# Reordering the adjacency turns, edge splitting and GRU-gate products across TensorE, ScalarE and VectorE in the per-graph pipeline step

A Trainium2 kernel in raw Bass, reviewed for correctness before it was run.

## The reference

~~~python
import numpy as np
import jax
import jax.numpy as jnp
def _softmax(x, axis=-1):
    return jax.nn.softmax(x, axis=axis)
def _gelu(x):
    return jax.nn.gelu(x, approximate=True)
def _silu(x):
    return jax.nn.silu(x)
def _sigmoid(x):
    return jax.nn.sigmoid(x)
def _layernorm(x, axis=-1, eps=1e-05):
    m = jnp.mean(x, axis=axis, keepdims=True)
    v = jnp.var(x, axis=axis, keepdims=True)
    return (x - m) / jnp.sqrt(v + eps)
def _scatter_add(tgt, idx, src, axis=0):
    return tgt.at[idx].add(src)
def _segment_sum(src, seg, n):
    return jax.ops.segment_sum(src, seg, n)
kernel_name = 'mk_adj_ffn_d2_adj_r2_ed9d74'
def setup_inputs(seed: int=0):
    np.random.seed(seed)
    _w = jnp.asarray
    def _rec_inputs():
        import jax
        import jax.numpy as jnp
        _gk = jax.random.key(seed)
        x = -0.0002928 + 1 * jax.random.normal(jax.random.fold_in(_gk, 1), (16, 512, 128), jnp.float32)
        _a = jax.random.bernoulli(jax.random.fold_in(_gk, 2), 0.03125, (16, 512, 512))
        _a = jnp.logical_or(_a, jnp.swapaxes(_a, -1, -2))
        _a = jnp.logical_or(_a, jnp.eye(512, dtype=bool))
        _af = _a.astype(jnp.float32)
        _af = _af * jax.random.uniform(jax.random.fold_in(_gk, 3), (16, 512, 512), jnp.float32, 0.05, 1)
        adj = _af
        return (x, adj)
    x, adj = _rec_inputs()
    def _L0_gnn_setup():
        import jax, jax.numpy as jnp
        import numpy as np
        B, N, F_IN, F_OUT = (8, 1024, 128, 128)
        key = jax.random.key(seed)
        k1, k2, k3, k4 = jax.random.split(key, 4)
        node_features = jax.random.normal(k1, (B, N, F_IN), dtype=jnp.float32)
        adj_matrix = jax.random.uniform(k2, (B, N, N), dtype=jnp.float32)
        lim = 1.0 / np.sqrt(F_IN)
        W = jax.random.uniform(k3, (F_OUT, F_IN), minval=-lim, maxval=lim, dtype=jnp.float32)
        b = jax.random.uniform(k4, (F_OUT,), minval=-lim, maxval=lim, dtype=jnp.float32)
        return {'node_features': node_features, 'adj_matrix': adj_matrix, 'W': W, 'b': b}
    _L0_gnn_all = _L0_gnn_setup()
    _L0_gnn_in = {k: v for k, v in _L0_gnn_all.items() if k in ('W', 'b')}
    del _L0_gnn_all
    def _L0_ffn_setup():
        import jax, jax.numpy as jnp
        import numpy as np
        IN_CH = 128
        OUT_CH = 128
        key = jax.random.key(seed)
        kx, kw, kb = jax.random.split(key, 3)
        x = jax.random.normal(kx, (8, 2048, IN_CH), dtype=jnp.float32)
        bound = 1.0 / np.sqrt(IN_CH)
        weight = jax.random.uniform(kw, (OUT_CH, IN_CH), dtype=jnp.float32, minval=-bound, maxval=bound)
        bias = jax.random.uniform(kb, (OUT_CH,), dtype=jnp.float32, minval=-bound, maxval=bound)
        return {'x': x, 'weight': weight, 'bias': bias}
    _L0_ffn_all = _L0_ffn_setup()
    _L0_ffn_in = {k: v for k, v in _L0_ffn_all.items() if k in ('weight', 'bias')}
    del _L0_ffn_all
    def _L1_gnn_setup():
        import jax, jax.numpy as jnp
        import numpy as np
        from jax import lax
        DIM = 128
        EPS = 1e-05
        def _bn(h, g, b, m, v):
            scale = g / jnp.sqrt(v + EPS)
            return h * scale[None, :, None] + (b - m * scale)[None, :, None]
        def _conv1d(h, w, pad):
            return lax.conv_general_dilated(h, w, window_strides=(1,), padding=[(pad, pad)], dimension_numbers=('NCH', 'OIH', 'NCH'))
        key = jax.random.key(seed)
        ks = jax.random.split(key, 16)
        bs, n, d = (16, 1024, DIM)
        s = 0.05
        return {'x': jax.random.normal(ks[0], (bs, n, d), jnp.float32), 'mask': jnp.ones((bs, n, n), jnp.float32), 'w_se': jax.random.normal(ks[1], (3, d), jnp.float32) * s, 'b_se': jnp.zeros((3,), jnp.float32), 'conv1_w': jax.random.normal(ks[2], (d, d, 1), jnp.float32) * s, 'bn1_g': jnp.ones((d,), jnp.float32), 'bn1_b': jnp.zeros((d,), jnp.float32), 'bn1_m': jnp.zeros((d,), jnp.float32), 'bn1_v': jnp.ones((d,), jnp.float32), 'conv2_w': jax.random.normal(ks[3], (d, d, 17), jnp.float32) * s, 'bn2_g': jnp.ones((d,), jnp.float32), 'bn2_b': jnp.zeros((d,), jnp.float32), 'bn2_m': jnp.zeros((d,), jnp.float32), 'bn2_v': jnp.ones((d,), jnp.float32), 'w_msg': jax.random.normal(ks[4], (d, d), jnp.float32) * s, 'b_msg': jnp.zeros((d,), jnp.float32), 'w_ih': jax.random.normal(ks[5], (3 * d, 2 * d), jnp.float32) * s, 'b_ih': jnp.zeros((3 * d,), jnp.float32), 'w_hh': jax.random.normal(ks[6], (3 * d, d), jnp.float32) * s, 'b_hh': jnp.zeros((3 * d,), jnp.float32)}
    _L1_gnn_all = _L1_gnn_setup()
    _L1_gnn_in = {k: v for k, v in _L1_gnn_all.items() if k in ('w_se', 'b_se', 'conv1_w', 'bn1_g', 'bn1_b', 'bn1_m', 'bn1_v', 'conv2_w', 'bn2_g', 'bn2_b', 'bn2_m', 'bn2_v', 'w_msg', 'b_msg', 'w_ih', 'b_ih', 'w_hh', 'b_hh')}
    del _L1_gnn_all
    def _L1_ffn_setup():
        import jax, jax.numpy as jnp
        import numpy as np
        C = 128
        EPS = 1e-05
        N_ITERS = 30
        def _layernorm(x, w, bias):
            mu = jnp.mean(x, axis=-1, keepdims=True)
            var = jnp.mean(jnp.square(x - mu), axis=-1, keepdims=True)
            return (x - mu) * jax.lax.rsqrt(var + EPS) * w + bias
        key = jax.random.key(seed)
        kx, kw, kb, klw, klb = jax.random.split(key, 5)
        x = jax.random.normal(kx, (8, 1024, C), dtype=jnp.float32)
        bound = 1.0 / np.sqrt(C)
        W = jax.random.uniform(kw, (C, C), minval=-bound, maxval=bound, dtype=jnp.float32)
        b = jax.random.uniform(kb, (C,), minval=-bound, maxval=bound, dtype=jnp.float32)
        ln_w = jnp.ones((C,), dtype=jnp.float32)
        ln_b = jnp.zeros((C,), dtype=jnp.float32)
        return {'x': x, 'ln_w': ln_w, 'ln_b': ln_b, 'W': W, 'b': b}
    _L1_ffn_all = _L1_ffn_setup()
    _L1_ffn_in = {k: v for k, v in _L1_ffn_all.items() if k in ('ln_w', 'ln_b', 'W', 'b')}
    del _L1_ffn_all
    return {'x': x, 'adj': adj, 'L0_gnn_W': _L0_gnn_in['W'], 'L0_gnn_b': _L0_gnn_in['b'], 'L0_ffn_weight': _L0_ffn_in['weight'], 'L0_ffn_bias': _L0_ffn_in['bias'], 'L1_gnn_w_se': _L1_gnn_in['w_se'], 'L1_gnn_b_se': _L1_gnn_in['b_se'], 'L1_gnn_conv1_w': _L1_gnn_in['conv1_w'], 'L1_gnn_bn1_g': _L1_gnn_in['bn1_g'], 'L1_gnn_bn1_b': _L1_gnn_in['bn1_b'], 'L1_gnn_bn1_m': _L1_gnn_in['bn1_m'], 'L1_gnn_bn1_v': _L1_gnn_in['bn1_v'], 'L1_gnn_conv2_w': _L1_gnn_in['conv2_w'], 'L1_gnn_bn2_g': _L1_gnn_in['bn2_g'], 'L1_gnn_bn2_b': _L1_gnn_in['bn2_b'], 'L1_gnn_bn2_m': _L1_gnn_in['bn2_m'], 'L1_gnn_bn2_v': _L1_gnn_in['bn2_v'], 'L1_gnn_w_msg': _L1_gnn_in['w_msg'], 'L1_gnn_b_msg': _L1_gnn_in['b_msg'], 'L1_gnn_w_ih': _L1_gnn_in['w_ih'], 'L1_gnn_b_ih': _L1_gnn_in['b_ih'], 'L1_gnn_w_hh': _L1_gnn_in['w_hh'], 'L1_gnn_b_hh': _L1_gnn_in['b_hh'], 'L1_ffn_ln_w': _L1_ffn_in['ln_w'], 'L1_ffn_ln_b': _L1_ffn_in['ln_b'], 'L1_ffn_W': _L1_ffn_in['W'], 'L1_ffn_b': _L1_ffn_in['b']}
def reference(x, adj, L0_gnn_W, L0_gnn_b, L0_ffn_weight, L0_ffn_bias, L1_gnn_w_se, L1_gnn_b_se, L1_gnn_conv1_w, L1_gnn_bn1_g, L1_gnn_bn1_b, L1_gnn_bn1_m, L1_gnn_bn1_v, L1_gnn_conv2_w, L1_gnn_bn2_g, L1_gnn_bn2_b, L1_gnn_bn2_m, L1_gnn_bn2_v, L1_gnn_w_msg, L1_gnn_b_msg, L1_gnn_w_ih, L1_gnn_b_ih, L1_gnn_w_hh, L1_gnn_b_hh, L1_ffn_ln_w, L1_ffn_ln_b, L1_ffn_W, L1_ffn_b):
    import jax
    import jax.numpy as jnp
    def _L0_gnn_ref(node_features, adj_matrix, W, b):
        import jax, jax.numpy as jnp
        import numpy as np
        B, N, F_IN, F_OUT = (8, 1024, 128, 128)
        degree = jnp.sum(adj_matrix, axis=-1)
        d_inv_sqrt = jnp.power(degree, -0.5)
        d_inv_sqrt = jnp.where(jnp.isinf(d_inv_sqrt), 0.0, d_inv_sqrt)
        norm_adj = adj_matrix * d_inv_sqrt[:, :, None] * d_inv_sqrt[:, None, :]
        transformed = jnp.einsum('bnf,of->bno', node_features, W) + b
        output = jnp.einsum('bnm,bmo->bno', norm_adj, transformed)
        return jax.nn.relu(output)
    def _L0_ffn_ref(x, weight, bias):
        import jax, jax.numpy as jnp
        import numpy as np
        IN_CH = 128
        OUT_CH = 128
        return jnp.einsum('bsi,oi->bso', x, weight) + bias
    def _L1_gnn_ref(x, mask, w_se, b_se, conv1_w, bn1_g, bn1_b, bn1_m, bn1_v, conv2_w, bn2_g, bn2_b, bn2_m, bn2_v, w_msg, b_msg, w_ih, b_ih, w_hh, b_hh):
        import jax, jax.numpy as jnp
        import numpy as np
        from jax import lax
        DIM = 128
        EPS = 1e-05
        def _bn(h, g, b, m, v):
            scale = g / jnp.sqrt(v + EPS)
            return h * scale[None, :, None] + (b - m * scale)[None, :, None]
        def _conv1d(h, w, pad):
            return lax.conv_general_dilated(h, w, window_strides=(1,), padding=[(pad, pad)], dimension_numbers=('NCH', 'OIH', 'NCH'))
        d = x.shape[-1]
        xc = jnp.transpose(x, (0, 2, 1))
        h = _bn(_conv1d(xc, conv1_w, 0), bn1_g, bn1_b, bn1_m, bn1_v)
        h = jax.nn.relu(h)
        h = _bn(_conv1d(h, conv2_w, 8), bn2_g, bn2_b, bn2_m, bn2_v)
        x_conv = jnp.transpose(jax.nn.relu(h + xc), (0, 2, 1))
        s = x @ w_se.T + b_se
        sq = jnp.sum(s * s, axis=-1)
        dist = sq[:, :, None] + sq[:, None, :] - 2.0 * jnp.einsum('bnd,bmd->bnm', s, s)
        A = jnp.exp(-dist) * mask
        msg = jax.nn.relu(x @ w_msg.T + b_msg)
        x_nmp = jnp.einsum('bnm,bmd->bnd', A, msg)
        x_in = jnp.concatenate([x_conv, x_nmp], axis=-1)
        gi = x_in @ w_ih.T + b_ih
        gh = x @ w_hh.T + b_hh
        gi_r, gi_z, gi_n = (gi[..., :d], gi[..., d:2 * d], gi[..., 2 * d:])
        gh_r, gh_z, gh_n = (gh[..., :d], gh[..., d:2 * d], gh[..., 2 * d:])
        r = jax.nn.sigmoid(gi_r + gh_r)
        z = jax.nn.sigmoid(gi_z + gh_z)
        nn_ = jnp.tanh(gi_n + r * gh_n)
        return (1.0 - z) * nn_ + z * x
    def _L1_ffn_ref(x, ln_w, ln_b, W, b):
        import jax, jax.numpy as jnp
        import numpy as np
        C = 128
        EPS = 1e-05
        N_ITERS = 30
        def _layernorm(x, w, bias):
            mu = jnp.mean(x, axis=-1, keepdims=True)
            var = jnp.mean(jnp.square(x - mu), axis=-1, keepdims=True)
            return (x - mu) * jax.lax.rsqrt(var + EPS) * w + bias
        def step(h, _):
            h = h + 0.01 * jnp.tanh(h)
            h = h * jax.nn.sigmoid(h)
            h = _layernorm(h, ln_w, ln_b)
            h = jnp.einsum('bsc,dc->bsd', h, W) + b
            return (h, None)
        x, _ = jax.lax.scan(step, x, None, length=N_ITERS)
        return x
    x = x + _L0_gnn_ref(_layernorm(x, axis=-1), adj, L0_gnn_W, L0_gnn_b)
    x = x + _L0_ffn_ref(_layernorm(x, axis=-1), L0_ffn_weight, L0_ffn_bias)
    x = x + _L1_gnn_ref(_layernorm(x, axis=-1), adj, L1_gnn_w_se, L1_gnn_b_se, L1_gnn_conv1_w, L1_gnn_bn1_g, L1_gnn_bn1_b, L1_gnn_bn1_m, L1_gnn_bn1_v, L1_gnn_conv2_w, L1_gnn_bn2_g, L1_gnn_bn2_b, L1_gnn_bn2_m, L1_gnn_bn2_v, L1_gnn_w_msg, L1_gnn_b_msg, L1_gnn_w_ih, L1_gnn_b_ih, L1_gnn_w_hh, L1_gnn_b_hh)
    x = x + _L1_ffn_ref(_layernorm(x, axis=-1), L1_ffn_ln_w, L1_ffn_ln_b, L1_ffn_W, L1_ffn_b)
    return x
_drawn_inputs = setup_inputs
def setup_inputs(seed=0):
    import zlib
    import numpy as np
    out = dict(_drawn_inputs(seed))
    spreads = {'L1_gnn_b_se': (0.0, 0.8),
     'L1_gnn_bn1_g': (1.0, 0.2),
     'L1_gnn_bn1_b': (0.0, 0.309),
     'L1_gnn_bn1_m': (0.0, 0.282),
     'L1_gnn_bn1_v': (1.0, 0.6),
     'L1_gnn_bn2_g': (1.0, 0.2),
     'L1_gnn_bn2_b': (0.0, 0.525),
     'L1_gnn_bn2_m': (0.0, 0.435),
     'L1_gnn_bn2_v': (1.0, 0.6),
     'L1_gnn_b_msg': (0.0, 0.1),
     'L1_gnn_b_ih': (0.0, 0.1),
     'L1_gnn_b_hh': (0.0, 0.273),
     'L1_ffn_ln_w': (1.0, 0.2),
     'L1_ffn_ln_b': (0.0, 0.1)}
    factors = {}
    for name, (base, spread) in spreads.items():
        noise = np.random.default_rng([zlib.crc32(name.encode()), seed]).standard_normal(out[name].shape)
        drawn = base * np.exp(spread * noise) if base else spread * noise
        out[name] = jnp.asarray(drawn.astype(out[name].dtype))
    for name, factor in factors.items():
        out[name] = (out[name] * factor).astype(out[name].dtype)
    return out
~~~

## The kernel before

This version passed the check below.

Parts that the change does not touch are left out, as marked.

~~~python
from contextlib import ExitStack
import concourse.bass as bass
from concourse import mybir
F32 = mybir.dt.float32
BF16 = mybir.dt.bfloat16
F32R = mybir.dt.float32r
I32 = mybir.dt.int32
ALU = mybir.AluOpType
ACT = mybir.ActivationFunctionType
AX_X = mybir.AxisListType.X
P = 128
B, N, C = 16, 512, 128
NT = N // P
TAPS = 17
HALO = TAPS // 2
PHASE = N // 2 + HALO
EDGE = HALO // 2 - 1
INNER = N // 2 + 1
EPS = 1e-5
ITERS = 30
STEP = 0.01
GT = 8
GROUPS = B * NT // GT
GN = GT * P
NSE = 3
QUAD = 32
KD = 3 * QUAD + 3 * NSE
KB = 2 * QUAD + 1
LAG_S = 1
LAG_M = 4
LAG_P = 5
LAG_T = 6
PAIR = 2 * GT
LAG_ROOT = 3
BY_POWER = 4
LINKS = 7
EARLY = 7
SEED_SLOPE = -0.5
SEED = 1593424000.0 - 2.0 ** 31
# ... lines 40 to 42 left out
LESS = [3.0 * share * share for share in (SHARE_0, SHARE_1, SHARE_2)]
# ... lines 44 to 54 left out
def build(nc, x, adj, w0, b0, wf, bf, w_se, b_se, conv1_w, bn1, conv2_w, bn2, w_msg, b_msg,
          w_ih, b_ih, w_hh, b_hh, ln_w, ln_b, w1, b1, out):
    with ExitStack() as ctx:
        def sb(name, shape, dt=F32):
            return ctx.enter_context(nc.sbuf_tensor(name, shape, dt))
        def sem(name):
            return ctx.enter_context(nc.semaphore(name))
# ... lines 62 to 74 left out
        def sba(name, shape, dt=F32):
            return phase_a.enter_context(nc.sbuf_tensor(name, shape, dt))
        def split(name, shape):
            return sba(name + "_h", shape, F32R), sba(name + "_l", shape, F32R)
        with ExitStack() as under:
            work = under.enter_context(nc.sbuf_tensor("work", [P, 20 * N], F32))
# ... lines 81 to 91 left out
        NSPLIT = TAPS + 10
# ... lines 93 to 127 left out
        with ExitStack() as under:
            emb_f = [[under.enter_context(nc.sbuf_tensor(f"emb_f{w}{k}", [KD, N], F32)) for k in range(2)] for w in range(2)]
            msg_tok = under.enter_context(nc.sbuf_tensor("msg_tok", [P, NT, C], F32))
# ... lines 131 to 135 left out
        with ExitStack() as under:
            n_act = under.enter_context(nc.sbuf_tensor("n_act", [P, N], F32))
# ... lines 138 to 146 left out
        psum = ctx.enter_context(nc.psum_tensor("psum", [P, 8, N], F32))
        bank = [psum[:, i, :] for i in range(8)]
        TURN_A, TURN_B, TURN_X, TOK, CONV, CHAN, DIST_A, DIST_B = range(8)
# ... lines 150 to 152 left out
        VAR = 2
        GUESS = [(1, 3), (0, 4)]
# ... lines 155 to 272 left out
        EMB_BIAS = [(1, 0, 1.0), (1, 2, 1.0), (3, 2, 1.0), (5, 0, 2.0), (5, 1, 1.0), (7, 1, 1.0)]
        EMB_CONST = [(0, 0, 1.0), (0, 2, 1.0), (1, 1, -1.0), (2, 2, 1.0), (3, 0, 1.0), (3, 1, 1.0),
                     (4, 0, 2.0), (4, 1, 1.0), (5, 2, -1.0), (6, 1, 1.0), (7, 0, 1.0), (7, 2, 1.0)]
        NSMALL = len(small) + 4
# ... lines 277 to 282 left out
        NWEIGHTS = len(weights)
        FILLS = 8
        SUM_FILLS = 2
# ... lines 286 to 374 left out
        def _(pool):
# ... lines 376 to 401 left out
            def edges(b, p, mt):
                pool.wait_ge(s_exp, 4 * b + mt + 1)
                pool.tensor_tensor(edge[:, mt, :], edge[:, mt, :], adj_t[p][:, mt, :], ALU.mult).then_inc(s_edge_p, 1)
            def edge_low(b, mt):
                pool.wait_ge(s_edge_hi_p, 2 * b + mt // 2 + 1)
                pool.tensor_tensor(edge_l[:, mt, :], edge[:, mt, :], edge_h[:, mt, :].bitcast(F32),
# ... lines 408 to 510 left out
        def _(pe):
# ... lines 512 to 528 left out
            def turn_weights(first, last):
                for f in range(first, last):
                    wait(pe, s_wlow, f - 3)
                    for i in range(4 if f < FILLS - 1 else 3):
# ... lines 533 to 538 left out
                        elif k < NSPLIT:
                            src = nat[:, k - TAPS + N_IH, :]
                        else:
                            src, rows = nat[0:NSE, N_SE, :], NSE
                        m = pe.transpose(bank[CONV + f % 4][:, C * i:C * i + rows], src, ident[0:rows, 0:rows])
                    m.then_inc(s_wturn, 1)
            def turn_sums():
                for k in range(SUM_FILLS):
                    pe.wait_ge(s_sums, k + 1)
                    if k == 0:
                        pe.wait_ge(s_wlow, FILLS - 1)
                    else:
                        pe.wait_ge(s_whigh, FILLS)
                    for i in range(4):
                        m = pe.transpose(bank[DIST_A + k][:, C * i:C * i + C], sum_nat[k][:, i, :], ident[:])
                    m.then_inc(s_wturn, 1)
            def w(j):
                return wt[0][:, j, :], wt[1][:, j, :]
            def product(dst, lhs, rhs, start=True, stop=True):
                pe.matmul(dst, lhs[0], rhs[0], start=start, stop=False)
                pe.matmul(dst, lhs[0], rhs[1], start=False, stop=False)
# ... lines 560 to 571 left out
            def aggregate(q, first, last):
                for mt in range(first, last):
                    m = pe.matmul(bank[TURN_B], xs[:, mt, :], adj_t[q][:, mt, :], start=(mt == 0), stop=(mt == NT - 1))
                return m
            def adj_turn(d, p, mt):
                if mt >= 2:
                    pe.wait_ge(s_adjt_even if mt == 2 else s_adjt_odd, 2 * d + 1)
                bk = bank[TURN_A if mt % 2 == 0 else TURN_B]
                for t in range(NT):
                    m = pe.transpose(bk[:, P * t:P * t + P], adj_in[p][:, t, P * mt:P * mt + P], ident[:])
                m.then_inc(s_adj_turned, 1)
            def step(b, p, c, d):
                q = 1 - p
                l1 = exists(b)
                l0 = c is not None
                def turn_adjacency(first, last):
                    if first == 0:
                        pe.wait_ge(s_in[p], loaded(d, p))
# ... lines 590 to 593 left out
                def common():
                    if isinstance(b, int) and b == 0:
                        pe.wait_ge(s_wlow, FILLS - 1 + SUM_FILLS)
                    pe.wait_ge(s_h1_lo, b + 1)
                    for i in range(HALO + 1):
                        weight = (wsum[0][:, i, :], wsum[1][:, i, :]) if i < HALO else w(CONV2 + TAPS - 1)
                        m = product(bank[TURN_X][:, 0:N // 2], weight, cut(h_odd, i, N // 2), start=(i == 0), stop=(i == HALO))
                    m.then_inc(s_common, 1)
                def conv2(first, last):
# ... lines 603 to 607 left out
                    for k in range(first, last):
                        phase, i = (0, k) if k <= HALO else (1, k - HALO - 1)
                        moving = [x[:, phase, i:i + N // 2] for x in diff_s]
                        m = product(bank[CONV][:, N // 2 * phase:N // 2 * phase + N // 2], w(CONV2 + 2 * i + phase), moving,
                                    start=(i == 0), stop=(i == HALO - phase))
                    if last == TAPS:
# ... lines 614 to 626 left out
                if l1:
                    if isinstance(b, int) and b == 0:
                        pe.wait_ge(s_ready, 1)
                    pe.wait_ge(s_xt[2], b + 1)
                    pe.wait_ge(s_xl, b + 1)
                    wait(pe, s_x_nmp_lo, b)
                    product(bank[CHAN], w(CONV1), cut(xc_s, 0, N)).then_inc(s_conv1, 1)
                    pe.wait_ge(s_xc, b + 1)
                    pe.wait_ge(s_x2, b + 1)
                    tokens(bank[TOK], xc[p], MSG, s_msg)
                if l0:
                    if b is None:
                        keep_awake(DIST_B, 7)
                    pe.wait_ge(s_xs, c + 1)
                    pe.wait_ge(s_adjt_even, 2 * c + 2)
                    pe.wait_ge(s_adjt_odd, 2 * c + 2)
                    if b is not None:
                        wait(pe, s_gh_n, b)
                    aggregate(q, 0, 2)
                if l1:
                    pe.wait_ge(s_h1, 2 * b + 2)
                    product(bank[CHAN][0:KD, :], [x[:].rearrange("p q i -> p (q i)")[:, 0:KD] for x in wse],
                            cut(xc_s, 0, N)).then_inc(s_emb, 1)
                if l0:
                    aggregate(q, 2, NT).then_inc(s_q, 1)
                if l1:
                    common()
                if l0:
                    if b is None:
                        pe.wait_ge(s_wfull, 1)
# ... lines 657 to 677 left out
                if d is not None and b is not None:
                    turn_adjacency(0, 2)
                if l0:
                    if b is None:
                        keep_awake(TURN_B, 8)
                    if later(b):
                        pe.wait_ge(s_x3, b)
                    turn(1, c)
                conv2(15, 16)
                dist(2)
                dist(3)
                if l0:
                    if b is None:
                        keep_awake(TURN_B, 3)
                    pe.wait_ge(s_xt[1], c + 1)
                    pe.wait_ge(s_agg_scaled, c + 1)
                    tokens(bank[TOK], xh_t, WF, s_ffn)
                    if b is None:
                        turn_weights(4, FILLS)
                conv2(16, TAPS)
                if d is not None and b is None:
                    if l0:
                        pe.wait_ge(s_rows_read, 1)
                    turn_adjacency(0, 2)
                if d is not None:
                    turn_adjacency(2, NT)
                if l1:
                    x_in = cut(xc_s, 0, N)
                    pe.wait_ge(s_exp, 4 * b + 4)
                    product(bank[DIST_A], w(HH), x_in, stop=False)
                    product(bank[DIST_B], w(HH + 1), x_in, stop=False)
                    if d is not None:
                        pe.wait_ge(s_adjt_odd, 2 * d + 2)
                    elif not l0:
                        pe.wait_ge(s_gh_n, b)
                    product(bank[TURN_B], w(HH + 2), x_in).then_inc(s_ghn_ps, 1)
                    pe.wait_ge(s_msg_tok, b + 1)
                    for mt in (1, 0, 3, 2):
                        if mt % 2 == 0:
                            pe.wait_ge(s_edge_lo_p, 2 * b + mt // 2 + 1)
                        else:
                            pe.wait_ge(s_edge_lo_v, 2 * b + mt // 2 + 1)
                        m = product(bank[CHAN], (msg_h[:, mt, :], msg_l[:, mt, :]), (edge_h[:, mt, :], edge_l[:, mt, :]),
                                    start=(mt == 1), stop=(mt == 2))
                    m.then_inc(s_nmp, 1)
                    x_c, x_n = cut(x_conv, 0, N), cut(x_nmp, 0, N)
                    pe.wait_ge(s_x_conv, 2 * b + 1)
                    pe.wait_ge(s_x_conv_lo, b + 1)
                    product(bank[DIST_A], w(IH), x_c, start=False, stop=False)
                    product(bank[DIST_B], w(IH + 2), x_c, start=False, stop=False)
                if l0:
                    turn(2, c)
                    if b is None:
                        turn_sums()
                if l1:
                    pe.wait_ge(s_x_nmp, b + 1)
                    pe.wait_ge(s_x_nmp_lo, b + 1)
                    product(bank[DIST_A], w(IH + 1), x_n, start=False).then_inc(s_r_ps, 1)
                    if d is not None:
                        pe.wait_ge(s_adjt_even, 2 * d + 2)
                    else:
                        pe.wait_ge(s_n_pre, b)
                    product(bank[TURN_A], w(IH + 4), x_c, stop=False)
                    product(bank[TURN_A], w(IH + 5), x_n, start=False).then_inc(s_gin_ps, 1)
                if l1:
                    product(bank[DIST_B], w(IH + 3), x_n, start=False).then_inc(s_z_ps, 1)
            steps(pe, step)
            def product_group(it, k):
                s = (it - 1) * GROUPS + k
                pe.wait_ge(f_state, s + 1)
                for h in range(2):
                    for t in range(NT):
                        m = pe.matmul(y_ps[k % 2][:, h, C * t:C * t + C], y_all[:, GT * k + NT * h + t, :],
                                      w1c_t[:] if h == centred(k) else w1_t[:], start=(h == centred(k) and t == 0), stop=True, skip_group_check=True)
                    if h == 0 and ends(it, ITERS) and k == GROUPS - 1:
                        m.then_inc(f_half, 1)
                m.then_inc(f_mm, 1)
            def bias_free(it, k):
                if ends(it, 0) or (ends(it, 1) and k == 0):
                    pe.wait_ge(s_x3, B)
                elif ends(it, ITERS) and k > 0:
                    pe.wait_ge(f_out, k)
                else:
                    pe.wait_ge(f_u, it * GROUPS + k)
            def bias(k):
# ... lines 763 to 770 left out
            def slot(it, k):
# ... lines 772 to 775 left out
                if before is not None:
                    i, j, s = before
                    if ends(i, 0) and j == 0:
                        pe.wait_ge(s_conv_pre, B)
                        ones_row(CONV)
                    elif ends(i, 0) and j == 1:
                        pe.wait_ge(s_r, B)
                        ones_row(DIST_A)
                    else:
                        pe.wait_ge(f_state, s - 1)
                    pe.wait_ge(f_norm, s + 1)
                for n in range(GT):
                    if before is not None:
                        if n == NT:
                            if ends(i, 0) and j == 0:
                                pe.wait_ge(s_x_nmp_lo, B)
                            else:
                                pe.wait_ge(f_state, s)
                        t = (n + NT * centred(j)) % GT
                        rows = P - 1 if n < NT else P
                        m = pe.transpose(g_ps[j % 2][0:rows, t // NT, P * (t % NT):P * (t % NT) + P],
                                         tiles(h_ring[j % 4])[:, t, 0:rows], ident[:])
# ... lines 798 to 804 left out
        def _(act):
            act.wait_ge(s_wturn0, 1)
            act.activation(w_full[:, W0:W0 + 2, :], tiles(bank[CONV])[:, 0:2, :], ACT.Copy).then_inc(s_wfull, 1)
            def vec(c):
                return bcol[:, c:c + 1]
            def weights_high(first, last):
                for f in range(first, last):
                    act.wait_ge(s_wturn, f + 1)
                    n = min(4, NSPLIT - 4 * f)
                    ins = act.activation(wt[0][:, 4 * f:4 * f + n, :], tiles(bank[CONV + f % 4])[:, 0:n, :], ACT.Copy)
                    if f == FILLS - 2:
                        ins = act.activation(parts_se(0), embedding(), ACT.Copy)
                    ins.then_inc(s_whigh, 1)
                if last < FILLS - 1:
                    return
                act.wait_ge(s_wturn, FILLS)
                act.activation(w1c_t[:], bank[CONV + (FILLS - 1) % 4][:, 2 * C:3 * C], ACT.Copy)
                act.activation(w1_t[:], bank[CONV + (FILLS - 1) % 4][:, 0:C], ACT.Copy)
                act.activation(w_full[:, MSG, :], bank[CONV + (FILLS - 1) % 4][:, C:2 * C], ACT.Copy).then_inc(s_whigh, 1)
                act.wait_ge(s_vectors, 1)
            def sums_high():
                for k in range(SUM_FILLS):
                    act.wait_ge(s_wturn, FILLS + k + 1)
                    act.activation(wsum[0][:, 4 * k:4 * k + 4, :], tiles(bank[DIST_A + k]), ACT.Copy).then_inc(s_whigh, 1)
            def adjt_even(c, q, mt):
                act.wait_ge(s_adj_turned, 4 * c + mt + 1)
                wait(act, s_edge_p, 2 * (c - 1))
                wait(act, s_edge_v, 2 * (c - 1))
                act.activation(adj_t[q][:, mt, :], bank[TURN_A], ACT.Copy).then_inc(s_adjt_even, 1)
            def exp(b, mt):
                act.wait_ge(s_dist, 4 * b + mt + 1)
                wait(act, s_nmp, b)
                act.activation(edge[:, mt, :], bank[DIST_A + mt % 2], ACT.Exp).then_inc(s_exp, 1)
            def edge_high(b, mt):
                if mt % 2 == 0:
                    act.wait_ge(s_edge_p, 2 * b + mt // 2 + 1)
                else:
                    act.wait_ge(s_edge_v, 2 * b + mt // 2 + 1)
                act.activation(edge_h[:, mt, :], edge[:, mt, :], ACT.Copy).then_inc(s_edge_hi_p if mt % 2 == 0 else s_edge_hi_v, 1)
            def silu(j, s):
                act.wait_ge(f_u, s + 1)
                act.activation(g_ring[j], u_ring[j % 2], ACT.Silu).then_inc(f_silu, 1)
            def tanh(it, k):
                if isinstance(it, int) and it == 0:
                    act.wait_ge(s_norm[3], GT // NT * (k + 1))
                    src = y_all[:, GT * k:GT * k + GT, :].rearrange("p t c -> p (t c)")
                else:
                    act.wait_ge(f_mm, (it - 1) * GROUPS + k + 1)
                    src = y_ps[k % 2].rearrange("p h n -> p (h n)")
                wait(act, f_u, it * GROUPS + k - 1)
                act.activation(t_ring[k % 2], src, ACT.Tanh).then_inc(f_tanh, 1)
            def state(j, s):
                act.wait_ge(f_turn, s + 1)
                act.activation(y_all[:, GT * j:GT * j + GT, :].rearrange("p t c -> p (t c)"),
                               g_ps[j % 2].rearrange("p h n -> p (h n)"), ACT.Copy).then_inc(f_state, 1)
            def slot(it, k):
                if not ends(it, ITERS):
# ... lines 862 to 872 left out
            def step(b, p, c, d):
                q = 1 - p
                l1 = exists(b)
                l0 = c is not None
                if l1:
                    act.wait_ge(s_conv1, b + 1)
                    wait(act, s_conv2, b)
                    act.activation(h_full[:, HALO:HALO + N], bank[CHAN], ACT.Relu, bias=vec(SH1), scale=vec(SC1)).then_inc(s_h1, 1)
                    act.activation(h_odd[0][:, EDGE + 1:EDGE + INNER], phases(bank[CHAN])[:, 1, :], ACT.Relu,
                                   bias=vec(SH1), scale=vec(SC1)).then_inc(s_h1, 1)
                    act.wait_ge(s_diff, b + 1)
                    act.activation(diff_s[0][:, :, EDGE:EDGE + INNER], diff[:, :, EDGE:EDGE + INNER], ACT.Copy).then_inc(s_diff_hi, 1)
                    act.wait_ge(s_emb, b + 1)
                    wait(act, s_emb_lo, b)
                    for m in range(2):
                        for k in range(2):
                            j = 4 * m + 2 * k
                            ins = act.activation(emb_f[m][k][:], bank[CHAN][0:KD, :], ACT.Identity,
                                                 bias=emb_vec[:, j + 1:j + 2], scale=emb_vec[:, j:j + 1])
                        ins.then_inc(s_emb_sg, 1)
                        if m == 0 and ends(b, B - 1):
                            candidate(b)
                if later(b) and not ends(b, B - 1):
                    candidate(b)
                if l0:
                    act.wait_ge(s_q, c + 1)
                    wait(act, s_ffn, c)
                    act.activation(xh_t[:], bank[TURN_B], ACT.Copy).then_inc(s_xt[0], 1)
                if ends(b, B):
                    tanh(0, 4)
# ... lines 903 to 908 left out
                if l1:
                    wait(act, s_dist, 4 * b)
                    for m, emb in enumerate((emb_m, emb_n)):
                        act.wait_ge(s_emb_v, 2 * b + m + 1)
                        act.activation(emb[:], emb_f[m][0][:], ACT.Copy).then_inc(s_emb_hi, 1)
                    act.wait_ge(s_msg_pre, b + 1)
                    wait(act, s_nmp, b)
                    if later(b):
                        act.wait_ge(s_upd, b)
                    act.activation(msg_h[:], msg_tok[:], ACT.Relu).then_inc(s_msg_hi, 1)
                    act.wait_ge(s_msg_hi, 2 * b + 1)
                    act.activation(msg_tok[:], msg_tok[:], ACT.Relu).then_inc(s_msg_hi, 1)
                    if ends(b, B - 1):
                        silu(0, 0)
                        silu(1, 1)
                    exp(b, 0)
                    exp(b, 1)
                if l0:
                    if b is None:
                        weights_high(0, 4)
                    act.wait_ge(s_turn[1], c + 1)
                    act.wait_ge(s_agg, c + 1)
                    act.activation(xh_t[:], bank[TURN_X], ACT.Copy, bias=1.0).then_inc(s_xt[1], 1)
                    if b is None:
                        weights_high(4, FILLS - 1)
                if l1:
                    exp(b, 2)
                    exp(b, 3)
                    edge_high(b, 1)
                    edge_high(b, 0)
                    edge_high(b, 3)
                if d is not None:
                    adjt_even(d, p, 0)
                if l1:
                    edge_high(b, 2)
                    act.wait_ge(s_conv_pre, b + 1)
                    wait(act, s_z_ps, b)
                    act.activation(x_conv[0][:], conv_pre[:], ACT.Relu, bias=vec(SH2)).then_inc(s_x_conv, 1)
                    act.wait_ge(s_x_conv, 2 * b + 1)
                    act.activation(conv_pre[:], conv_pre[:], ACT.Relu, bias=vec(SH2)).then_inc(s_x_conv, 1)
                if ends(b, B - 1):
                    tanh(0, 2)
                if ends(b, B - 1):
                    tanh(0, 3)
                if d is not None:
                    adjt_even(d, p, 2)
                if l1:
                    act.wait_ge(s_ghn_ps, b + 1)
                    wait(act, s_rh, b)
                    act.activation(gh_n, bank[TURN_B], ACT.Identity, bias=vec(HNB), scale=0.5).then_inc(s_gh_n, 1)
                    act.wait_ge(s_nmp, b + 1)
                    act.activation(x_nmp[0][:], bank[CHAN], ACT.Copy).then_inc(s_x_nmp, 1)
                if ends(b, B - 2):
                    tanh(0, 0)
                    tanh(0, 1)
                if ends(b, B - 1):
                    silu(2, 2)
                if l0:
                    act.wait_ge(s_turn[2], c + 1)
                    if later(b):
                        act.wait_ge(s_x_less_n, b)
                    act.activation(xc[q][:], bank[TURN_X], ACT.Copy).then_inc(s_xc, 1)
                    act.activation(xc_s[0][:], bank[TURN_X], ACT.Copy).then_inc(s_xt[2], 1)
                    if b is None:
                        sums_high()
                if l1:
                    act.wait_ge(s_r_ps, b + 1)
                    act.activation(gate_r, bank[DIST_A], ACT.Tanh, bias=vec(RZB), scale=0.5).then_inc(s_r, 1)
                if l1:
                    act.wait_ge(s_z_ps, b + 1)
                    wait(act, s_z_part, b)
                    act.activation(gate_z, bank[DIST_B], ACT.Tanh, bias=vec(ZZB), scale=0.5).then_inc(s_z, 1)
            steps(act, step)
            slots(act, slot)
        @block.vector
        def _(dve):
# ... lines 985 to 1082 left out
            def degree_parts(d):
                dve.wait_ge(s_deg, 3 * d + 1)
                dve.tensor_scalar(deg0[:, 0, :], deg[:], 0.0, None, ALU.not_equal).then_inc(s_deg, 1)
                dve.scalar_tensor_tensor(out=deg0[:, 1, :], in0=deg[:], scalar=0.0, in1=deg[:],
                                         op0=ALU.is_equal, op1=ALU.add).then_inc(s_deg, 1)
            def norm(w, n):
                dve.wait_ge(s_rs[w], 2 * n + 2)
                if w == 0:
                    wait(dve, s_turn[2], n)
                elif w == 1:
                    dve.wait_ge(s_xs, n + 1)
                    wait(dve, s_diff_lo, n)
                elif w == 2:
                    dve.wait_ge(s_turn[1], n + 1)
                for t in range(NT):
                    dst = xh[:, t:t + 1, :] if w < 3 else y_all[:, bass.ds(n * NT + t, 1), :]
                    ins = dve.tensor_scalar(dst, x_tok[:, bass.ds(n * NT + t, 1), :], ln_stat[:, w, t, 1:2],
                                            ln_rs[:, w, t:t + 1], ALU.subtract, ALU.mult)
                ins.then_inc(s_norm[w], 1)
            def adjt_odd(c, q, mt):
                dve.wait_ge(s_adj_turned, 4 * c + mt + 1)
                wait(dve, s_edge_p, 2 * (c - 1))
                dve.tensor_copy(adj_t[q][:, mt, :], bank[TURN_B]).then_inc(s_adjt_odd, 1)
            def edges(b, p, mt):
                dve.wait_ge(s_exp, 4 * b + mt + 1)
                dve.tensor_tensor(edge[:, mt, :], edge[:, mt, :], adj_t[p][:, mt, :], ALU.mult).then_inc(s_edge_v, 1)
            def edge_low(b, mt):
                dve.wait_ge(s_edge_hi_v, 2 * b + mt // 2 + 1)
                dve.tensor_tensor(edge_l[:, mt, :], edge[:, mt, :], edge_h[:, mt, :].bitcast(F32),
                                  ALU.subtract).then_inc(s_edge_lo_v, 1)
            def statistics_of(j, s, q):
                if q == 0:
                    dve.wait_ge(f_silu, s + 1)
                two = g_ring[j][:, 2 * C * q:2 * C * q + 2 * C].rearrange("p (o c) -> p c o", o=2)
                ins = dve.bn_stats(f_stat[:, j, 0, 2 * q:2 * q + 2, :].rearrange("p t w -> p (t w)"), two)
                if q == GT // 2 - 1:
                    ins.then_inc(f_bn, 1)
            def statistics(j, s):
                for q in range(GT // 2):
                    statistics_of(j, s, q)
            def scaled_sum(it, k):
                group = slice(GT * k, GT * k + GT)
                s = it * GROUPS + k
                dve.wait_ge(f_tanh, s + 1)
                wait(dve, f_silu, s - 1)
                if isinstance(it, int) and it == 0:
                    src = y_all[:, group, :].rearrange("p t c -> p (t c)")
                else:
                    src = y_ps[k % 2].rearrange("p h n -> p (h n)")
                dve.scalar_tensor_tensor(out=u_ring[k % 2], in0=t_ring[k % 2], scalar=STEP, in1=src,
# ... lines 1133 to 1164 left out
            def root_link(n, i, j, s):
                done = LINKS * pairs(i, j) + n
                if n == 0:
# ... lines 1168 to 1171 left out
                    dve.tensor_reduce(root[:, VAR, :].rearrange("p (g t) -> p g t", t=GT), squares, AX_X, ALU.add).then_inc(f_link, 1)
                elif n == 1:
                    dve.wait_ge(f_link, done)
                    dve.tensor_scalar(guess(0).bitcast(I32), twice(root[:, VAR, :]).bitcast(I32), SEED_SLOPE, SEED,
                                      ALU.mult, ALU.add).then_inc(f_link, 1)
                elif n == 2:
                    share(0, done)
                elif n == 3:
                    better(0, LESS[0], done)
                elif n == 4:
                    share(1, done)
                elif n == 5:
                    better(1, LESS[1], done)
                elif n == 6:
                    share(0, done)
                else:
                    dve.wait_ge(f_link, done)
                    dve.wait_ge(f_norm, s - 2)
                    dve.scalar_tensor_tensor(out=f_rs[:, both(j), :], in0=f_share[:], scalar=LESS[2],
                                             in1=root[:, GUESS[0][0], :], op0=ALU.subtract, op1=ALU.mult).then_inc(f_root, 1)
            def slot(it, k):
                if ends(it, ITERS):
                    residual(k)
                else:
                    scaled_sum(it, k)
                older = earlier(it, k, LAG_ROOT + (k + 1) % 2)
                first, last = (0, 5) if k % 2 else (5, LINKS + 1)
                if older is not None and first < last:
                    root_link(first, *older)
# ... lines 1201 to 1212 left out
            def step(b, p, c, d):
                q = 1 - p
                l1 = exists(b)
                l0 = c is not None
                if l0:
                    dve.wait_ge(s_norm[0], c + 1)
                    dve.wait_ge(s_dinv, 2 * c + 2)
# ... lines 1220 to 1222 left out
                    if b is None:
                        fold()
                if d is not None and (b is not None or not l0):
                    degree(d, p)
                    if b is None:
# ... lines 1228 to 1234 left out
                if l1:
                    dve.wait_ge(s_msg, b + 1)
                    wait(dve, s_nmp, b)
                    dve.tensor_tensor(msg_tok[:], tiles(bank[TOK]),
                                      bmsg_row[:].rearrange("p (o c) -> p o c", o=1).broadcast_to([P, NT, C]),
                                      ALU.add).then_inc(s_msg_pre, 1)
                if isinstance(b, int) and b == 0:
                    split_bias()
                if later(b):
                    dve.wait_ge(s_r, b)
                    dve.wait_ge(s_gh_n, b)
                    wait(dve, s_n, b - 1)
                    dve.scalar_tensor_tensor(out=n_pre, in0=gate_r, scalar=1.0, in1=gh_n,
# ... lines 1248 to 1265 left out
                if l1:
                    dve.wait_ge(s_common, b + 1)
                    wait(dve, s_x_conv_lo, b)
                    dve.scalar_tensor_tensor(out=phases(conv_pre[:]),
                                             in0=bank[TURN_X][:, 0:N // 2].rearrange("p (s m) -> p s m", s=1).broadcast_to([P, 2, N // 2]),
                                             scalar=vec(SC2), in1=phases(xc[p][:]), op0=ALU.mult,
                                             op1=ALU.add).then_inc(s_common_read, 1)
                if l0:
                    dve.wait_ge(s_agg, c + 1)
                    dve.tensor_tensor(agg_tok[:], tiles(bank[TOK]), spread(dinv[:], NT, C), ALU.mult).then_inc(s_agg_scaled, 1)
# ... lines 1276 to 1284 left out
                    for m, emb, first, last in ((0, emb_m, 2, 4), (1, emb_n, 1, 2), (1, emb_n, 3, 4)):
                        rows = slice(QUAD * first, min(QUAD * last, KD))
                        ins = dve.tensor_tensor(emb[rows, :], emb_f[m][0][rows, :], emb[rows, :].bitcast(F32), ALU.subtract)
                    ins.then_inc(s_emb_lo, 1)
                if later(b):
                    dve.wait_ge(s_back, b)
                    dve.tensor_tensor(x_graph(b - 1), x_graph(b - 1), tiles(bank[TURN_X]), ALU.add).then_inc(s_x3, 1)
                if l0:
                    norm(1, c)
                    if b is None:
                        degree_parts(d)
                        stats(0, d)
                        weights_low(0, 4)
                        take_rows()
                if ends(b, B - 1):
                    dve.wait_ge(s_x3, b)
                    stats(3, b - 1)
                    statistics(0, 0)
                    conv_sum(b)
                if l1:
                    edges(b, p, 1)
                if later(b) and not ends(b, B - 1):
                    dve.wait_ge(s_x3, b)
                    stats(3, b - 1)
                if l1:
                    edges(b, p, 3)
                    edge_low(b, 1)
                if l0:
                    dve.wait_ge(s_ffn, c + 1)
                    dve.tensor_tensor(x_graph(c), x_graph(c), tiles(bank[TOK]), ALU.add).then_inc(s_x2, 1)
                    dve.wait_ge(s_x2, c + 1)
                    stats(2, c)
                if d is not None:
                    adjt_odd(d, p, 1)
                if l1 and not ends(b, B - 1):
                    conv_sum(b)
                if l1:
                    edge_low(b, 3)
                if ends(b, B - 1):
                    statistics(1, 1)
                    scaled_sum(0, 2)
                if ends(b, B):
                    variance(2)
                    statistics(3, 3)
                if later(b) and not ends(b, B - 1):
                    norm(3, b - 1)
                if ends(b, B):
                    scaled_sum(0, 5)
                    variance(3)
                    statistics(4, 4)
                    scaled_sum(0, 6)
                    statistics(5, 5)
                if l0 and b is None:
                    weights_low(4, 6)
                    norm(2, c)
                    weights_low(6, 7)
                if d is not None:
                    adjt_odd(d, p, 3)
                if l0 and b is not None:
                    norm(2, c)
                if d is not None and b is not None:
                    stats(0, d)
                if l1:
                    dve.wait_ge(s_x_nmp, b + 1)
                    wait(dve, s_z_ps, b)
                    dve.tensor_tensor(x_nmp[1][:], bank[CHAN], x_nmp[0][:].bitcast(F32), ALU.subtract).then_inc(s_x_nmp_lo, 1)
                if ends(b, B - 2):
                    scaled_sum(0, 0)
                    scaled_sum(0, 1)
                if ends(b, B - 1):
# ... lines 1355 to 1357 left out
                    statistics(2, 2)
                if l0:
                    dve.wait_ge(s_xt[2], c + 1)
                    dve.tensor_tensor(xc_s[1][:], xc[q][:], xc_s[0][:].bitcast(F32), ALU.subtract).then_inc(s_xl, 1)
                if d is not None:
                    norm(0, d)
                    if b is None and l0:
                        ready()
                        sums_low()
            steps(dve, step)
            slots(dve, slot)
_INS = ['x', 'adj', 'L0_gnn_W', 'L0_gnn_b', 'L0_ffn_weight', 'L0_ffn_bias', 'L1_gnn_w_se', 'L1_gnn_b_se',
# ... lines 1370 to 1373 left out
def kernel(**inputs):
# ... lines 1375 to 1380 left out
    for name in _INS:
        a = _np.ascontiguousarray(inputs[name])
        arrays[f"in_{name}_dram"] = a
        aps[name] = nc.dram_tensor(f"in_{name}_dram", a.shape, _mybir.dt.from_np(a.dtype), kind="ExternalInput").ap()
    out = nc.dram_tensor("out_0_dram", inputs['x'].shape, _mybir.dt.float32, kind="ExternalOutput").ap()
# ... lines 1386 to 1394 left out
~~~

## The change

The change shortens the critical path of one pipeline step by evacuating the next adjacency's transposed tiles as soon as each destination row block is free. `adjt_even` now waits only for the GpSimd edge product that reads its own row block. `adjt_odd` drops its wait on `s_edge_p`, and for block 1 it moves directly behind the VectorE edge product of the same block. On TensorE the last two adjacency turns move behind the first two hidden-state products, and the third hidden-state product moves behind the message aggregation. ScalarE then evacuates `x_nmp` before `gh_n`.

~~~diff
--- before.py
+++ after.py
@@ -698,20 +698,16 @@
                 if d is not None and b is None:
                     if l0:
                         pe.wait_ge(s_rows_read, 1)
                     turn_adjacency(0, 2)
-                if d is not None:
-                    turn_adjacency(2, NT)
                 if l1:
                     x_in = cut(xc_s, 0, N)
                     pe.wait_ge(s_exp, 4 * b + 4)
                     product(bank[DIST_A], w(HH), x_in, stop=False)
                     product(bank[DIST_B], w(HH + 1), x_in, stop=False)
-                    if d is not None:
-                        pe.wait_ge(s_adjt_odd, 2 * d + 2)
-                    elif not l0:
-                        pe.wait_ge(s_gh_n, b)
-                    product(bank[TURN_B], w(HH + 2), x_in).then_inc(s_ghn_ps, 1)
+                if d is not None:
+                    turn_adjacency(2, NT)
+                if l1:
                     pe.wait_ge(s_msg_tok, b + 1)
                     for mt in (1, 0, 3, 2):
                         if mt % 2 == 0:
                             pe.wait_ge(s_edge_lo_p, 2 * b + mt // 2 + 1)
@@ -719,8 +715,13 @@
                             pe.wait_ge(s_edge_lo_v, 2 * b + mt // 2 + 1)
                         m = product(bank[CHAN], (msg_h[:, mt, :], msg_l[:, mt, :]), (edge_h[:, mt, :], edge_l[:, mt, :]),
                                     start=(mt == 1), stop=(mt == 2))
                     m.then_inc(s_nmp, 1)
+                    if d is not None:
+                        pe.wait_ge(s_adjt_odd, 2 * d + 2)
+                    elif not l0:
+                        pe.wait_ge(s_gh_n, b)
+                    product(bank[TURN_B], w(HH + 2), x_in).then_inc(s_ghn_ps, 1)
                     x_c, x_n = cut(x_conv, 0, N), cut(x_nmp, 0, N)
                     pe.wait_ge(s_x_conv, 2 * b + 1)
                     pe.wait_ge(s_x_conv_lo, b + 1)
                     product(bank[DIST_A], w(IH), x_c, start=False, stop=False)
@@ -827,10 +828,12 @@
                     act.wait_ge(s_wturn, FILLS + k + 1)
                     act.activation(wsum[0][:, 4 * k:4 * k + 4, :], tiles(bank[DIST_A + k]), ACT.Copy).then_inc(s_whigh, 1)
             def adjt_even(c, q, mt):
                 act.wait_ge(s_adj_turned, 4 * c + mt + 1)
-                wait(act, s_edge_p, 2 * (c - 1))
-                wait(act, s_edge_v, 2 * (c - 1))
+                if isinstance(c, int) and c < 2:
+                    pass
+                else:
+                    act.wait_ge(s_edge_p, 2 * (c - 2) + mt // 2 + 1)
                 act.activation(adj_t[q][:, mt, :], bank[TURN_A], ACT.Copy).then_inc(s_adjt_even, 1)
             def exp(b, mt):
                 act.wait_ge(s_dist, 4 * b + mt + 1)
                 wait(act, s_nmp, b)
@@ -933,32 +936,33 @@
                         weights_high(4, FILLS - 1)
                 if l1:
                     exp(b, 2)
                     exp(b, 3)
-                    edge_high(b, 1)
                     edge_high(b, 0)
-                    edge_high(b, 3)
                 if d is not None:
                     adjt_even(d, p, 0)
                 if l1:
+                    edge_high(b, 1)
+                    edge_high(b, 3)
                     edge_high(b, 2)
                     act.wait_ge(s_conv_pre, b + 1)
                     wait(act, s_z_ps, b)
                     act.activation(x_conv[0][:], conv_pre[:], ACT.Relu, bias=vec(SH2)).then_inc(s_x_conv, 1)
                     act.wait_ge(s_x_conv, 2 * b + 1)
                     act.activation(conv_pre[:], conv_pre[:], ACT.Relu, bias=vec(SH2)).then_inc(s_x_conv, 1)
                 if ends(b, B - 1):
                     tanh(0, 2)
+                if d is not None:
+                    adjt_even(d, p, 2)
+                if l1:
+                    act.wait_ge(s_nmp, b + 1)
+                    act.activation(x_nmp[0][:], bank[CHAN], ACT.Copy).then_inc(s_x_nmp, 1)
                 if ends(b, B - 1):
                     tanh(0, 3)
-                if d is not None:
-                    adjt_even(d, p, 2)
                 if l1:
                     act.wait_ge(s_ghn_ps, b + 1)
                     wait(act, s_rh, b)
                     act.activation(gh_n, bank[TURN_B], ACT.Identity, bias=vec(HNB), scale=0.5).then_inc(s_gh_n, 1)
-                    act.wait_ge(s_nmp, b + 1)
-                    act.activation(x_nmp[0][:], bank[CHAN], ACT.Copy).then_inc(s_x_nmp, 1)
                 if ends(b, B - 2):
                     tanh(0, 0)
                     tanh(0, 1)
                 if ends(b, B - 1):
@@ -1100,9 +1104,8 @@
                                             ln_rs[:, w, t:t + 1], ALU.subtract, ALU.mult)
                 ins.then_inc(s_norm[w], 1)
             def adjt_odd(c, q, mt):
                 dve.wait_ge(s_adj_turned, 4 * c + mt + 1)
-                wait(dve, s_edge_p, 2 * (c - 1))
                 dve.tensor_copy(adj_t[q][:, mt, :], bank[TURN_B]).then_inc(s_adjt_odd, 1)
             def edges(b, p, mt):
                 dve.wait_ge(s_exp, 4 * b + mt + 1)
                 dve.tensor_tensor(edge[:, mt, :], edge[:, mt, :], adj_t[p][:, mt, :], ALU.mult).then_inc(s_edge_v, 1)
@@ -1302,21 +1305,24 @@
                     statistics(0, 0)
                     conv_sum(b)
                 if l1:
                     edges(b, p, 1)
+                if d is not None and l1:
+                    adjt_odd(d, p, 1)
                 if later(b) and not ends(b, B - 1):
                     dve.wait_ge(s_x3, b)
                     stats(3, b - 1)
                 if l1:
                     edges(b, p, 3)
-                    edge_low(b, 1)
                 if l0:
                     dve.wait_ge(s_ffn, c + 1)
                     dve.tensor_tensor(x_graph(c), x_graph(c), tiles(bank[TOK]), ALU.add).then_inc(s_x2, 1)
                     dve.wait_ge(s_x2, c + 1)
                     stats(2, c)
-                if d is not None:
+                if d is not None and not l1:
                     adjt_odd(d, p, 1)
+                if l1:
+                    edge_low(b, 1)
                 if l1 and not ends(b, B - 1):
                     conv_sum(b)
                 if l1:
                     edge_low(b, 3)
~~~

## The check

The check is the build for the chip, then a run in the instruction-level simulator with its race detector on. The run must end, and the outputs must be finite and agree with the reference within bounds. The ways it can end:

A. it passes
B. a data race: two accesses to the same memory (SBUF, PSUM or DRAM) that nothing orders, a PSUM bank conflict among them
C. a semaphore race: a wait that different increments can meet, or an increment or clear that is not ordered with a wait and can change what the wait sees
D. deadlock or hang: instructions wait on each other for ever, whether the build finds the cycle, the simulator stops, or the run times out
E. NaN or inf turns up in an output or on the way
F. wrong values: finite, but they differ from the reference by more than the check allows
G. a read of memory that was never written or still holds another tile's data, or an access out of bounds
H. the build refuses the kernel: no space, an operand or instruction that the hardware rules do not allow, or a check of the builder such as low-precision accumulation
I. the chip stops the program with an error

## The review, before the run

In a full step `d = b + 2` and `c = b + 1`. So `adj_t[p]` is read by `edges(b, p, mt)` and overwritten by graph `d` in the same step. GpSimd reads blocks 0 and 2. VectorE reads blocks 1 and 3.

**Even blocks.** ScalarE writes them and GpSimd reads them. The new wait is `2 * (c - 2) + mt // 2 + 1`, which is 2b+1 for block 0 and 2b+2 for block 2. These match GpSimd's two increments per graph. Dropping `s_edge_v` is harmless because VectorE never reads even blocks in `edges`. Graphs 0 and 1 have no earlier edge reader, so the `pass` is right.

**TensorE's aggregate read of `adj_t[p]`.** It happened in step b-1. ScalarE waited `s_q` and VectorE waited `s_agg` there. Safe.

**Odd block 3.** Before `adjt_odd(d, p, 3)`, `edge_low(b, 3)` waits `s_edge_hi_v >= 2b+2`. ScalarE raises that only after `s_edge_v >= 2b+2`. The read by `edges(b, p, 3)` is therefore closed by a semaphore chain.

**Odd block 1: least trusted.** The old order ran `edge_low(b, 1)` first, giving the same chain through `s_edge_hi_v` and `s_edge_v`. The new order is `edges(b, p, 1)` and then `adjt_odd(d, p, 1)`. The first reads `adj_t[p][:, 1, :]` and the second writes it.
- The only remaining wait is `s_adj_turned >= 4d+2`. TensorE meets it in `turn_adjacency(0, 2)`, before `dist(2)`, and the code shown there does not depend on `s_edge_v`.
- Nothing but VectorE program order separates read from write. No wait on `s_edge_v >= 2b+1` replaces the lost chain.
- The kernel's own habit suggests program order is not enough for the detector. ScalarE waits `s_msg_hi, 2 * b + 1` before `act.activation(msg_tok[:], msg_tok[:], ACT.Relu)`. It waits `s_x_conv, 2 * b + 1` before rewriting `conv_pre`. Both guard only a same-engine write after read.
- The Trainium skill's VectorE page says a following instruction that is not held may start before the previous one finishes. It measures only read-after-write as stale, so the values would probably still be right. The exposure is to the detector.

**Banks.**
- TURN_B: turn 1, VectorE copy, turn 3 after `s_adjt_odd >= 2d+1`, VectorE copy, then the HH+2 product after `2d+2`. The next aggregate waits `s_gh_n`. Closed.
- TURN_A: turn 2 waits `s_adjt_even >= 2d+1` and the gate product waits `2d+2`. Closed.
- CHAN: ScalarE reads after `s_nmp`, VectorE after `s_x_nmp`, and the next CONV1 waits `s_x_nmp_lo`. Closed.
- DIST_A and DIST_B still wait `s_exp >= 4b+4` before the HH products. Later turns use other banks, so open accumulation groups are not cleared.

**Operands used later.** HH+2 reads `xc_s` later than before, but `turn(2, c)` still follows it on TensorE. ScalarE overwrites `xc_s` only after `s_turn[2]`. The earlier `x_nmp[0]` write follows `s_z_ps >= b`, so earlier readers are done.

**Deadlock.**
- VectorE's early `adjt_odd` needs only turn 1, which precedes `dist(2)` and `s_ffn`.
- Turn 2 needs `adjt_even(0)`, which needs `edge_high(0)` and GpSimd's first edge product.
- The aggregation needs `edge_low(3)`, which precedes `adjt_odd(3)`.
- ScalarE waits `s_nmp` and then `s_ghn_ps`, the same order in which TensorE produces them.
- At b = 15, `tanh(0, 3)` needs `f_u >= 2`, already supplied in step 14. No cycle found.

**Semaphores.** `edge_high` still increments 0 before 2 and 1 before 3 on their separate counters. Each changed wait has a single producing engine.

**Prologue.** With no `b`, the turn order is unchanged, and `adjt_odd(d, p, 1)` falls under `not l1`.

**Numerics.** Products and dtypes are unchanged, and no accumulation order changes within a bank.

A 0.36, B 0.51, C 0.02, D 0.06, E 0.01, F 0.02, G 0.01, H 0.01, I 0.00

Forecast: B

## The result

The version failed with a data race.

~~~text
RaceCondition: Single-core race (core 0)
WRITE(work) without proper synchronization with prior op READ(work) which is DVE instruction #130, but this WRITE is only synchronized with DVE instructions through #125.
Prior Instruction I-4050 : DVE TensorTensor wait:S[s_exp]>=2 out=[dt.float32@work_set+8704:[[10240, 128], [1, 512]]] in=[dt.float32@work_set+8704:[[10240, 128], [1, 512]], dt.float32@work_set+4608:[[10240, 128], [1, 512]]] op=AluOpType.mult  update:S[s_edge_v]++1
Current Instruction I-4052 : DVE TensorCopy wait:S[s_adj_turned]>=10 out=[dt.float32@work_set+4608:[[10240, 128], [1, 512]]] in=[dt.float32@psum_set+512:[[4096, 128], [1, 512]]]  update:S[s_adjt_odd]++1
~~~

## The repair

A later version passed the same check. Against the failing version:

~~~diff
--- before.py
+++ after.py
@@ -1099,18 +1099,20 @@
                 elif w == 2:
                     dve.wait_ge(s_turn[1], n + 1)
                 for t in range(NT):
                     dst = xh[:, t:t + 1, :] if w < 3 else y_all[:, bass.ds(n * NT + t, 1), :]
                     ins = dve.tensor_scalar(dst, x_tok[:, bass.ds(n * NT + t, 1), :], ln_stat[:, w, t, 1:2],
                                             ln_rs[:, w, t:t + 1], ALU.subtract, ALU.mult)
                 ins.then_inc(s_norm[w], 1)
             def adjt_odd(c, q, mt):
                 dve.wait_ge(s_adj_turned, 4 * c + mt + 1)
+                if not (isinstance(c, int) and c < 2):
+                    dve.wait_ge(s_edge_v, 2 * (c - 2) + mt // 2 + 1)
                 dve.tensor_copy(adj_t[q][:, mt, :], bank[TURN_B]).then_inc(s_adjt_odd, 1)
             def edges(b, p, mt):
                 dve.wait_ge(s_exp, 4 * b + mt + 1)
                 dve.tensor_tensor(edge[:, mt, :], edge[:, mt, :], adj_t[p][:, mt, :], ALU.mult).then_inc(s_edge_v, 1)
             def edge_low(b, mt):
                 dve.wait_ge(s_edge_hi_v, 2 * b + mt // 2 + 1)
                 dve.tensor_tensor(edge_l[:, mt, :], edge[:, mt, :], edge_h[:, mt, :].bitcast(F32),
                                   ALU.subtract).then_inc(s_edge_lo_v, 1)
             def statistics_of(j, s, q):
~~~

## Why

**The fault.** The change moves `adjt_odd(d, p, 1)` in VectorE's step to directly after `edges(b, p, 1)`. The first overwrites the block that the second reads.
- `edges` reads it: `dve.tensor_tensor(edge[:, mt, :], edge[:, mt, :], adj_t[p][:, mt, :], ALU.mult).then_inc(s_edge_v, 1)`.
- `adjt_odd` writes it: `dve.tensor_copy(adj_t[q][:, mt, :], bank[TURN_B]).then_inc(s_adjt_odd, 1)`, with `p` passed as `q`.

**Reading the message.**
- The prior op waits `S[s_exp]>=2`. Since `4 * b + mt + 1` is 2 with `mt = 1`, `b` is 0.
- The current op waits `S[s_adj_turned]>=10`. Since `4 * c + mt + 1` is 10 with `mt = 1`, the graph being loaded is 2.
- So this is the step with `b = 0` and `d = 2`. Both operands are the 512-element range at `work_set+4608`, which the first op has as its second input and the second op as its output.
- The copy's input `psum_set+512` is bank 1, `TURN_B`.
- In the new order the `if later(b)` branch with its statistics comes after both calls, so it puts nothing between the two.

**Why nothing orders them.** The copy's one wait is on `s_adj_turned`, which TensorE raises after its transposes. In the code shown, that path learns nothing of `s_edge_v` for this product. The tool says the same: the read is DVE instruction #130, and the write is synchronised only through #125.

**How the old order was covered.** Before the change, `edge_low(b, 1)` came between the two. It waits `s_edge_hi_v >= 2b+1`. ScalarE raises that in `edge_high(b, 1)`, which first does `act.wait_ge(s_edge_v, 2 * b + mt // 2 + 1)`. VectorE thus learned through ScalarE that its own product was finished. The new order puts `edge_low(b, 1)` after the copy, so the copy lost that wait. The copy also jumped over `dve.wait_ge(s_x2, c + 1)`, a wait on a VectorE instruction issued after the product; whether that wait alone would have satisfied the checker is not shown.

The deleted `wait(dve, s_edge_p, 2 * (c - 1))` counted GpSimd's products. In the code shown, those wait on `s_exp` and not on `s_edge_v`, so that line does not appear to have covered this pair. The repair passes without restoring it.

**The repair.** It adds `dve.wait_ge(s_edge_v, 2 * (c - 2) + mt // 2 + 1)`, guarded for `c < 2`.
- For `c = 2`, `mt = 1` the value is 1, exactly what `edges(0, p, 1)` raises. In general it is 2b+1 with `b = c - 2`.
- The wait is on the completion of the reading instruction, so it orders the pair. It is a cure, not a mask.
- It cannot deadlock, because the increment comes from an instruction earlier in VectorE's own order.
- Graphs 0 and 1 have no earlier edge reader of their buffers, so the guard skips nothing needed.
- For `mt = 3` the wait asks for 2b+2. `edge_low(b, 3)` already gave that order through `s_edge_hi_v`, so this part is redundant.

Every other part of the change stays as it was in the passing version, the TensorE reordering, the narrower wait in `adjt_even`, and ScalarE's new order among them.

**Not settled.** The tool reports one pair, in the step with `b = 0`. That later steps would be flagged too is expected from the code shown but was not run. What DVE instruction #125 is, and by which wait it was covered, is not shown.

## On a chip

The evidence shows only the checker's objection; harm on a chip is not settled. The Trainium skill's VectorE page says that a following instruction that is not held may start before the previous one finishes, but it measures stale data only for a read after a write. Here a copy overwrites a block that the earlier product may still be reading, in the same element order, and nothing shown says whether the copy can overtake it.

## The review in hindsight

The review was right about both the class and the place. The deciding step was to ask, for each odd block, what separated the VectorE read from the VectorE write. Block 3 was closed through `edge_low(b, 3)`. For block 1 it found "Nothing but VectorE program order separates read from write. No wait on `s_edge_v >= 2b+1` replaces the lost chain." The repair adds a wait on exactly that value.

It then judged whether the detector accepts program order by looking at the kernel's own habits: the waits on `s_msg_hi` and `s_x_conv` that guard only a same-engine write after read. That habit only suggested that such a pair needs a wait; the report showed it for this pair.

It also cleared the even blocks, the banks and the reordered TensorE work, and the repaired version passed with all of these unchanged.

## What to carry to other kernels

When an instruction is moved earlier on its own engine, list the waits of every instruction it jumps over. One of them may have been the only proof that a previous instruction of the same engine had finished, even when that proof came back through another engine. This race detector did not accept VectorE program order alone as ordering a write after a read of the same bytes. Check that an explicit drain stands between the two, or that the write waits, directly or through another engine, on a count that cannot be reached before that reader has finished.
